# A change to a kernel

A Trainium2 kernel in raw Bass. Each change is traced through the code before it is run; then its result is given, and at the end why.

## The inputs

The reference program's inputs, by name, type and shape:

~~~text
x: float32 [3125, 128]
src: int32 [100000]
dst: int32 [100000]
edge_type_8: int32 [100000]
L0_gnn_weight: float32 [4, 128, 128]
L0_gnn_w_ih: float32 [384, 128]
L0_gnn_w_hh: float32 [384, 128]
L0_gnn_b_ih: float32 [384]
L0_gnn_b_hh: float32 [384]
L1_gnn_W0: float32 [128, 128]
L1_gnn_b0: float32 [128]
L1_gnn_W1: float32 [128, 128]
L1_gnn_b1: float32 [128]
L2_gnn_weight: float32 [8, 128, 128]
L2_gnn_self_weight: float32 [128, 128]
L3_gnn_W_in: float32 [128, 256]
L3_gnn_b_in: float32 [256]
L3_gnn_router_W: float32 [3, 512, 8]
L3_gnn_router_b: float32 [3, 8]
L3_gnn_weak_W: float32 [3, 4, 256, 256]
L3_gnn_weak_b: float32 [3, 4, 256]
L3_gnn_strong_W1: float32 [3, 4, 256, 512]
L3_gnn_strong_b1: float32 [3, 4, 512]
L3_gnn_strong_W2: float32 [3, 4, 512, 256]
L3_gnn_strong_b2: float32 [3, 4, 256]
L3_gnn_conf_W: float32 [3, 256, 1]
L3_gnn_conf_b: float32 [3, 1]
L3_gnn_W_out: float32 [256, 128]
L3_gnn_b_out: float32 [128]
~~~

## The kernel

This version passes the check below. Parts that the changes do not touch are left out, as marked.

~~~python
from contextlib import ExitStack
import numpy as np
import concourse.bass as bass
from concourse import mybir
dt = mybir.dt
F32, F16, BF16, F8 = dt.float32, dt.float16, dt.bfloat16, dt.float8e4
I32, U16, U8 = dt.int32, dt.uint16, dt.uint8
ALU = mybir.AluOpType
ACT = mybir.ActivationFunctionType
AX = mybir.AxisListType
P = 128
BANK = 512
WN = 4
SLOTS = 2
ALIGN = 32
GW = 8
COUNT_MAX = 7
EPS = 1e-5
FIXED = 4096.0
def build_program(nc, x, src, dst, et, g_w, g_ih, g_hh, g_bih, g_bhh, c_w0, c_b0, c_w1, c_b1,
                  r_w, r_self, m_win, m_bin, m_rw, m_rb, m_ww, m_wb, m_w1, m_b1, m_w2, m_b2,
                  m_cw, m_cb, m_wout, m_bout, out):
    N, D = x.shape
    E = src.shape[0]
    NT = -(-N // P)
    NP = NT * P
# ... lines 27 to 37 left out
    CH = [(c, min(BANK, N - c)) for c in range(0, N, BANK)]
    EP = 125
# ... lines 40 to 45 left out
    engines = {"pe": nc.tensor, "dve": nc.vector, "act": nc.scalar, "pool": nc.gpsimd, "sp": nc.sync}
# ... lines 47 to 54 left out
    def need(k, *tokens):
        for t in tokens:
            if t is None:
                continue
            if isinstance(t, list):
                need(k, *t)
                continue
            sem, value = t
            if seen[k].get(sem.name, 0) < value:
                engines[k].wait_ge(sem, value)
                seen[k][sem.name] = value
    slots = {}
    def dma(k, name, out_, in_, **kw):
        if name not in slots:
            slots[name] = [top.enter_context(nc.semaphore(f"dma_{name}")), 0]
        s = slots[name]
        engines[k].dma_start(out_, in_, **kw).then_inc(s[0], 16)
        s[1] += 16
        return s[0], s[1]
    def gather(name, out_, table, idx):
        if name not in slots:
            slots[name] = [top.enter_context(nc.semaphore(f"dma_{name}")), 0]
        s = slots[name]
        nc.gpsimd.indirect_dma_start(out=out_, out_offset=None, in_=table,
                                     in_offset=bass.IndirectOffsetOnAxis(ap=idx, axis=0)).then_inc(s[0], 16)
        s[1] += 16
        return s[0], s[1]
    def V(inst):
        return tick("dve", inst)
    def S(inst):
        return tick("act", inst)
    def G(inst):
        return tick("pool", inst)
    def T(inst):
        return tick("pe", inst)
# ... lines 90 to 92 left out
    def sbuf(ctx, name, shape, dtype):
        made.append(name)
        return ctx.enter_context(nc.sbuf_tensor(f"{name}_{len(made)}", shape, dtype))
    def barrier():
        nc.all_engine_barrier()
    vec, act, pool, pe, sp = nc.vector, nc.scalar, nc.gpsimd, nc.tensor, nc.sync
# ... lines 99 to 105 left out
    invd_row = nc.dram_tensor("invd_row", (N,), F32).ap()
    SUMS = NREL * NP + P
    feat = nc.dram_tensor("features", (NP, D), F32).ap()
    sums = nc.dram_tensor("edge_sums", (SUMS, D), F32).ap()
    degs8 = nc.dram_tensor("type_degrees", (SUMS, D), F32).ap()
# ... lines 111 to 113 left out
    bank = [top.enter_context(nc.psum_tensor(f"bank{i}", [P, BANK], F32)) for i in range(8)]
    A = sbuf(top, "counts", [P, NT, NC], F8)
    ident = sbuf(top, "ident", [P, P], F32)
    ones_bf = sbuf(top, "ones_bf", [P, 1], BF16)
# ... lines 118 to 120 left out
    xn = sbuf(top, "x_nodes", [P, NT, D], F32)
    t_ones = V(vec.memset(ones_f[:], 1.0))
    t_onesb = V(vec.memset(ones_bf[:], 1.0))
    need("pool", t_ones)
    t_ident = G(pool.affine_select(out=ident[:], in_=ones_f[:], compare_op=ALU.is_equal, fill=0.0, base=0,
                                   pattern=[[-1, P]], channel_multiplier=1))
# ... lines 127 to 130 left out
    for i0 in range(0, NT - 1, 4):
        t_x.append(dma("sp", f"x_{i0}", xn[:, i0:i0 + 4, :],
                       x[i0 * P:(i0 + 4) * P, :].rearrange("(i p) f -> p i f", p=P)))
    with scope() as c1:
        thr = sbuf(c1, "thr", [P, WB], F32)
        row = sbuf(c1, "row", [P, WB], I32)
        with scope() as c0:
# ... lines 138 to 140 left out
            ld = [dma("sp", "l" + n, ew[n][:], a.rearrange("(p c) -> p c", p=EP))
# ... lines 142 to 164 left out
            t_lb = dma("sp", "last_in", lastb[:], bass.AP(last_dram.tensor, 0, [[0, P], [1, NLG]]))
# ... lines 166 to 179 left out
        with scope() as c0:
# ... lines 181 to 186 left out
            def v(inst):
                need("dve", V(inst))
# ... lines 189 to 216 left out
            for i in range(3):
                for b in range(WB):
                    for j in range(SLOTS):
# ... lines 220 to 225 left out
                        src_ = bank[k][:, 0:P].rearrange("p (g w) -> p g w", w=GW)
# ... lines 227 to 253 left out
        for g in range(NG):
            q = g % 2
            sc = [scal[:, i, g].rearrange("p j w -> p (j w)")[:, None, :] for i in range(3)]
# ... lines 257 to 269 left out
            for w in range(GW):
# ... lines 271 to 279 left out
                for j in range(SLOTS):
# ... lines 281 to 285 left out
                    t_h = pe.matmul(ho, oh_w[q][:, :, u], oh_c[q][:, :, u], start=(j == 0), stop=(j == SLOTS - 1))
# ... lines 287 to 331 left out
    bank_free = [None] * 8
    scale_tmp = {}
    fast = True
# ... lines 335 to 338 left out
    def sum_all(nm):
        if not fast:
            scatter_sum(nm, sums, [("src", "to_dst")])
    def now(k):
        return done[k], count[k]
    def v(inst):
        t_ = V(inst)
        need("dve", t_)
        return t_
    def s_(inst):
        t_ = S(inst)
        need("act", t_)
# ... lines 351 to 358 stand in the diff
            sq_ = sbuf(c, "ln_sq", [P, NT, D], F32)
            st_ = sbuf(c, "ln_st", [P, 3, NT], F32)
            need("dve", *t_x)
            v(vec.tensor_reduce(st_[:, 0, :], xn[:], axis=AX.X, op=ALU.add))
# ... lines 363 to 380 left out
    def to_feature_rows(ht, hn, width=N):
        toks = []
        for i0 in range(0, NT, 4):
# ... lines 384 to 386 left out
            for i in range(i0, min(i0 + 4, NT)):
                r_ = rows_of(i)
                tt = pe.transpose(bank[k][:, w_:w_ + r_], hn[0:r_, i, :], ident[0:r_, 0:r_])
                w_ += r_
            need("act", T(tt))
# ... lines 392 to 425 stand in the diff
            bank_free[bk] = v(vec.tensor_scalar(h16[0:r_, i0:i0 + n_, :], s3, scale, None, ALU.mult))
            return [bank_free[bk]]
        hi, lo = (h16[0:r_, part, i0:i0 + n_, :] for part in range(2))
        need("act", tok)
        t1_ = S(act.activation(hi, s3, ACT.Copy, scale=scale))
        need("dve", tok, t1_)
        bank_free[bk] = V(vec.scalar_tensor_tensor(lo, s3, scale, hi, ALU.mult, ALU.subtract))
        return [t1_, bank_free[bk]]
# ... lines 434 to 456 left out
    def scatter_sum(nm, target, passes):
# ... lines 458 to 460 left out
        with scope() as c:
# ... lines 462 to 472 left out
            wide_, eq, before, msg, cur, new = (take(P) for _ in range(6))
# ... lines 474 to 488 left out
            need("pool", G(pool.affine_select(out=low[:], in_=ones_f[:], compare_op=ALU.is_gt, fill=0.0, base=0,
                                              pattern=[[-1, P]], channel_multiplier=1)))
            need("pool", G(pool.iota(spare[:], pattern=[[0, 1]], base=NREL * NP, channel_multiplier=1,
                                     allow_small_or_imprecise_dtypes=True)))
            for from_, to_ in passes:
# ... lines 494 to 498 left out
                with nc.Fori(0, ET) as t_:
                    vec.tensor_copy(gi[:], frm[:, bass.ds(t_, 1)]).then_inc(s_dve, 1)
                    vec.tensor_copy(si[:], to[:, bass.ds(t_, 1)]).then_inc(s_dve, 1)
# ... lines 502 to 506 left out
                    pool.indirect_dma_start(out=msg[:], out_offset=None, in_=feat,
                                            in_offset=bass.IndirectOffsetOnAxis(ap=gi[:], axis=0)).then_inc(s_feat, 16)
                    pool.indirect_dma_start(out=cur[:], out_offset=None, in_=target,
                                            in_offset=bass.IndirectOffsetOnAxis(ap=si[:], axis=0)).then_inc(s_sum, 16)
                    pe.wait_ge(s_dve, 4)
                    pe.matmul(bank[0][:, 0:P], wide_[:], ident[:], start=True, stop=True).then_inc(s_pe, 1)
# ... lines 513 to 515 left out
                    vec.tensor_tensor(before[:], eq[:], low[:], ALU.mult).then_inc(s_dve, 1)
                    vec.wait_ge(s_dve, 6)
                    vec.tensor_reduce(rep[:], before[:], axis=AX.X, op=ALU.max).then_inc(s_dve, 1)
                    vec.wait_ge(s_dve, 7)
                    vec.scalar_tensor_tensor(before[:, 0:1], spare[:], sf[:, 0:1], rep[:], ALU.subtract, ALU.mult).then_inc(s_dve, 1)
                    vec.wait_ge(s_dve, 8)
                    vec.tensor_tensor(wi[:], before[:, 0:1], sf[:], ALU.add).then_inc(s_dve, 1)
# ... lines 523 to 527 left out
                    vec.tensor_tensor(new[:], bank[1][:, 0:P], cur[:], ALU.add).then_inc(s_dve, 1)
                    pool.wait_ge(s_dve, 10)
                    pool.indirect_dma_start(out=target, out_offset=bass.IndirectOffsetOnAxis(ap=wi[:], axis=0),
                                            in_=new[:], in_offset=None).then_inc(s_put, 16)
# ... lines 532 to 535 left out
                    pool.dma_reset(range(s_feat.num, s_put.num + 1))
                    for s in loop_sems:
                        pool.sem_clear(s)
# ... lines 539 to 558 stand in the diff
        with scope() as c1:
            nd = sbuf(c1, "nd", [EP, 3, N // EP], F32)
            if fast:
                degs = sbuf(c1, "degs", [1, N], F32)
# ... lines 563 to 586 left out
    def symmetric_steps(ctx):
# ... lines 588 to 592 left out
        for j in range(NT):
# ... lines 594 to 600 left out
            for i0 in range(0, NT, 4):
# ... lines 602 to 604 left out
                for i in range(n_):
                    m = pe.transpose(bank[k][:, i * P:(i + 1) * P], rs[:, (i0 + i) * P:(i0 + i + 1) * P].bitcast(F32), ident[:])
                t_t = T(m)
# ... lines 608 to 613 stand in the diff
        scale_tmp["sym"] = free_cols
        yield
    def step(bg):
        next(bg, None)
    def block_gru():
        with scope() as c:
            hn = sbuf(c, "g_hn", [P, NT, D], F32)
            layer_norm(hn)
            NL = g_w.shape[0]
            h16 = [feature_pair(c, f"g_h16{i}") for i in range(2)]
            ht = sbuf(c, "g_ht", [P, N], F32)
# ... lines 625 to 646 left out
            t_h = split_fixed(h16[0], hn)
            t_ht = to_feature_rows(ht, hn)
# ... lines 649 to 652 left out
            bg = symmetric_steps(c) if fast else iter(())
            BR, BZ, BI, BH, BM, BT = 2, 3, 4, 5, 6, 7
            last_use = {}
            def gate(ci, l, t_agg):
                c_, cw = CH[ci]
                q = ci % 2
                ag, m_, r_, z_, t_, n_ = (buf[b][q][:, 0:cw] for b in ("ag", "m", "r", "z", "t", "n"))
# ... lines 660 to 688 left out
                v(vec.tensor_tensor(t_, t_, z_, ALU.mult))
                last_use[("dve", q)] = t0 = v(vec.tensor_tensor(h_, t_, n_, ALU.add))
                return t0
# ... lines 692 to 717 stand in the diff
    def block_gcn():
        with scope() as c:
            hn = sbuf(c, "c_hn", [P, NT, D], F32)
            layer_norm(hn)
            h16 = feature_pair(c, "c_h16")
# ... lines 723 to 727 left out
            sc = sbuf(c, "c_sc", [P, 4], F32)
            buf = {n_: [sbuf(c, f"c_{n_}{i}", [P, BANK], F32) for i in range(2)] for n_ in ("ag", "t", "o")}
            ld = [dma("sp", "c_w0", w01[0][:], c_w0), dma("sp", "c_w1", w01[1][:], c_w1),
                  dma("act", "c_b0", b01[:, 0:1], c_b0.rearrange("(p a) -> p a", a=1)),
                  dma("act", "c_b1", b01[:, 1:2], c_b1.rearrange("(p a) -> p a", a=1)),
                  dma("sp", "c_dinv", dinv[:], bass.AP(dinv_row.tensor, 0, [[0, P], [1, N]]))]
            t_h = split_fixed(h16, hn)
            for k in ("pe", "act", "dve"):
# ... lines 736 to 745 stand in the diff
                need("act", t_agg[ci], use.get(("ag", q)), use.get(("t", q)))
                bank_free[q] = t0 = S(act.activation(ag, bank[q][:, 0:cw], ACT.Copy, scale=1.0 / FIXED))
                need("pe", t0, bank_free[2 + q])
                use[("ag", q)] = t0 = T(pe.matmul(bank[2 + q][:, 0:cw], w01[0][:], ag, start=True, stop=True))
                need("act", t0)
                bank_free[2 + q] = t0 = S(act.activation(t_, bank[2 + q][:, 0:cw], ACT.Identity, bias=b01[:, 0:1]))
                need("dve", t0)
                use[("t", q)] = v(vec.tensor_tensor(y_, t_, dinv[:, c_:c_ + cw], ALU.mult))
                v(vec.tensor_reduce(mx[:, ci:ci + 1], y_, axis=AX.X, op=ALU.max, apply_absolute_value=True))
# ... lines 755 to 775 stand in the diff
                bank_free[q] = v(vec.scalar_tensor_tensor(ag, bank[q][:, 0:cw], sc[:, 2:3], yt[:, c_:c_ + cw],
                                                          ALU.mult, ALU.add))
                t0 = v(vec.tensor_tensor(ag, ag, dinv[:, c_:c_ + cw], ALU.mult))
                need("pe", t0, bank_free[2 + q])
                use[("ag", q)] = t0 = T(pe.matmul(bank[2 + q][:, 0:cw], w01[1][:], ag, start=True, stop=True))
# ... lines 781 to 791 stand in the diff
            h16 = feature_pair(c, "r_h16")
# ... lines 793 to 904 stand in the diff
        KB = H // P
        NWK, NSG = m_ww.shape[1], m_w1.shape[1]
        NE = NWK + NSG
        FB = m_w1.shape[3] // P
        with scope() as c:
            h2 = sbuf(c, "m_h", [P, NT, H], F32)
            bcast = sbuf(c, "m_bias", [P, NE * H], F32)
            agg = sbuf(c, "m_agg", [P, KB, BANK], F32)
            hT = sbuf(c, "m_hT", [P, KB, BANK], F32)
# ... lines 914 to 919 stand in the diff
            t_prio = G(pool.iota(prio[:], pattern=[[-1, NE]], base=NE, channel_multiplier=0,
                                 allow_small_or_imprecise_dtypes=True))
            t_wo = [dma("act", "m_wo", wout[:], m_wout.rearrange("(k p) o -> p k o", p=P)),
                    dma("act", "m_bo", bout[:], bass.AP(m_bout.tensor, m_bout.offset, [[0, P], [1, D]]))]
            with scope() as c0:
# ... lines 925 to 931 left out
                ld = [dma("act", "m_win", win[:], m_win),
# ... lines 933 to 936 left out
                for i0 in range(0, NT, 4):
# ... lines 938 to 945 left out
                    for k in range(n_):
                        b_ = (i0 + k) % 6
# ... lines 948 to 953 left out
            with scope() as c0:
                h16 = feature_pair(c0, "m_h16", H)
# ... lines 956 to 966 left out
                invd = sbuf(c0, "m_invd", [P, BANK], F32)
# ... lines 968 to 972 left out
                for l in range(NLAY):
                    ld_r = [dma("act", "m_rw", rw[:, :, 0:NE], m_rw[l].rearrange("(k p) e -> p k e", p=P)),
                            dma("act", "m_cw", rw[:, 0:KB, NE:NE + 1], m_cw[l].rearrange("(k p) e -> p k e", p=P), allow_slow_non_contiguous=True),
                            dma("act", "m_rb", rb[:, 0:NE], bass.AP(m_rb.tensor, m_rb.offset + l * NE, [[0, P], [1, NE]])),
                            dma("act", "m_cb", rb[:, NE:NE + 1], bass.AP(m_cb.tensor, m_cb.offset + l, [[0, P], [1, 1]]))]
                    ld_w1 = [dma("sp", f"m_w1{e}", w1[:, e], m_w1[l, e].rearrange("(k p) f -> p k f", p=P)) for e in range(NSG)]
                    ld_b1 = dma("act", "m_b1", b1[:], m_b1[l].rearrange("e (k p) -> p (e k)", p=P), allow_slow_non_contiguous=True)
                    ld_w2 = [dma("sp", f"m_w2{e}", w2[:, e], m_w2[l, e].rearrange("(k p) h -> p k h", p=P)) for e in range(NSG)]
# ... lines 981 to 987 stand in the diff
                    t0 = v(vec.tensor_reduce(sc[0:1, 1:2], bank[6][0:1, 0:P], axis=AX.X, op=ALU.max))
                    need("pe", t0)
                    t0 = T(pe.matmul(bank[7][:, 0:1], ones_f[0:1, :], sc[0:1, 1:2], start=True, stop=True))
# ... lines 991 to 995 left out
                    t_h = []
                    if not fast:
                        t_h = [v(vec.tensor_scalar(h16, h2[:], sc[:, 1:2], None, ALU.mult))]
# ... lines 999 to 1004 left out
                    use = {}
                    t_route = {}
                    t_agg = {}
                    def edges(ci):
# ... lines 1009 to 1015 stand in the diff
                                need("pe", t_h[i // 5])
                                for part in range(2):
                                    m = pe.matmul(bank[kb][:, 0:cw], h16[:, part, i, kb * P:(kb + 1) * P],
# ... lines 1019 to 1043 stand in the diff
                                lhs = (hT if kk < KB else agg)[:, kk % KB, k * P:k * P + r_]
# ... lines 1045 to 1051 stand in the diff
                        l_ = lg[0:R_, 0:n_, 0:NE]
                        v(vec.tensor_tensor(lg_, bank[2][0:R_, 0:n_ * (NE + 1)].rearrange("p (t e) -> p t e", e=NE + 1),
                                            rb[0:R_, None, :].to_broadcast([R_, n_, NE + 1]), ALU.add))
                        bank_free[2] = now("dve")
# ... lines 1056 to 1077 left out
                        g_ = gates[ci % 2][0:R_, 0:n_, :]
# ... lines 1079 to 1084 left out
                    def hidden(ci, e):
                        c_, cw = CH[ci]
                        need("pe", ld_w1[e])
                        need("act", ld_b1)
                        for f in range(FB):
                            b_ = 4 + n_sh[0] % 2
                            s_i = n_sh[0] % NSH
                            n_sh[0] += 1
                            need("pe", bank_free[b_])
                            for kb in range(KB):
                                m = pe.matmul(bank[b_][:, 0:cw], w1[:, e, kb, f * P:(f + 1) * P], agg[:, kb, 0:cw],
                                              start=(kb == 0), stop=(kb == KB - 1))
                            t0 = use["agg"] = T(m)
                            need("act", t0, use.get(("sh", s_i)))
                            bank_free[b_] = t0 = S(act.activation(sh[s_i][:, 0:cw], bank[b_][:, 0:cw], ACT.Relu,
                                                                  bias=b1[:, e * FB + f:e * FB + f + 1]))
                            blk[(e, f)] = (s_i, t0)
# ... lines 1102 to 1108 stand in the diff
                            for f in range(FB):
                                s_i, t0 = blk[(e, f)]
                                need("pe", t0)
                                m = pe.matmul(bank[b_][0:r_, 0:H], sh[s_i][:, k * P:k * P + r_], w2[:, e, f, :],
                                              start=(f == 0), stop=(f == FB - 1))
                            t0 = T(m)
                            for f in range(FB):
                                use[("sh", blk[(e, f)][0])] = t0
                            q = k % 2
                            ge = NWK + e
                            need("dve", t0, t_route[ci])
                            bank_free[b_] = v(vec.tensor_tensor(tmp[q][0:r_, :], bank[b_][0:r_, 0:H],
                                                                bcast[0:r_, ge * H:(ge + 1) * H], ALU.add))
                            use[("g", ci % 2)] = v(vec.scalar_tensor_tensor(
                                h2[0:r_, i, :], tmp[q][0:r_, :], gates[ci % 2][0:r_, k, ge:ge + 1], h2[0:r_, i, :],
# ... lines 1124 to 1130 stand in the diff
                                need("pe", bank_free[b_])
                                for kb in range(KB):
                                    m = pe.matmul(bank[b_][0:r_, :], agg[:, kb, k * P:k * P + r_],
                                                  ww[:, kb, pr * BANK:(pr + 1) * BANK], start=(kb == 0), stop=(kb == KB - 1))
# ... lines 1135 to 1138 left out
                                for x_ in range(BANK // H):
                                    e = pr * (BANK // H) + x_
                                    w_ = wtmp[0:r_, x_ * H:(x_ + 1) * H]
                                    v(vec.tensor_scalar(w_, w_, 0.0, gates[ci % 2][0:r_, k, e:e + 1], ALU.max, ALU.mult))
                                    use[("g", ci % 2)] = v(vec.tensor_tensor(h2[0:r_, i, :], h2[0:r_, i, :], w_, ALU.add))
                    block_sums = [sums, degs8]
                    if not fast:
# ... lines 1146 to 1161 stand in the diff
                xr = xn
                t_x = dma("sp", "unpark", xr[:].rearrange("p i f -> p (i f)"), xpark)
                need("dve", t_x, *t_wo)
                need("pe", *t_wo)
                out_full, out_tail = node_rows(out)
# ... lines 1167 to 1173 stand in the diff
                        for i, k in ts:
                            m = pe.transpose(bank[b_][:, k * P:(k + 1) * P], h2[:, i, kb * P:(kb + 1) * P], ident[:])
                        wd_ = len(ts) * P
# ... lines 1177 to 1179 left out
                    for i, k in ts:
                        r_ = rows_of(i)
                        b_ = 4 + i % 2
# ... lines 1183 to 1191 left out
                    i0, n_ = ts[0][0], len(ts)
# ... lines 1193 to 1217 left out
    with nc.Else():
        count.update(at_branch)
        for n_, s in slots.items():
# ... lines 1221 to 1225 left out
        fast = False
# ... lines 1227 to 1246 left out
~~~

## The check

Each version is built for the chip and then run in the instruction-level simulator with its race detector on. The run must end, and the outputs must be finite and agree with the reference within bounds. A version can fail by a data race, a semaphore race, a deadlock, NaN or inf, wrong values, a read of memory that it has not written, or a refusal by the build. The simulator fills memory that was never written with NaN and refuses most reads of bytes that still belong to an earlier tile.

## Change 1, to the kernel above

~~~diff
--- before.py
+++ after.py
@@ -351,8 +351,8 @@
         return t_
     def rows_of(i):
         return P if i < NT - 1 else TAIL
-    def tiles_of(ci):
-        c, cw = CH[ci]
+    def tiles_of(ch):
+        c, cw = ch
         return [(c // P + k, k) for k in range(-(-cw // P))]
     def layer_norm(hn):
         with scope() as c:
@@ -392,34 +392,39 @@
             bank_free[k] = S(act.activation(ht[:, i0 * P:i0 * P + w_], bank[k][:, 0:w_], ACT.Copy))
             toks.append(bank_free[k])
         return toks[-1]
-    def sum_edges(bk, h16, ci, tok):
+    def sum_edges(bk, h16, ch, tok, before=None, aside=None):
         if not fast:
-            return load_sums(bk, sums, 0, ci)
-        c, cw = CH[ci]
-        need("pe", bank_free[bk], tok)
+            need("pe", *tok.values())
+            return load_sums(bk, sums, 0, ch)
+        c, cw = ch
+        need("pe", bank_free[bk])
         for i in range(NT):
+            if before and i in before:
+                before[i]()
+            need("pe", tok[i])
+            if aside is not None and i % 3 == 2 and cw == BANK:
+                step(aside)
             for part in range(2):
                 m = pe.matmul(bank[bk][:, 0:cw], h16[:, part, i, :], A[:, i, c:c + cw],
                               start=(i == 0 and part == 0), stop=(i == NT - 1 and part == 1))
         return T(m)
-    def node_tiles_to_bank(bk, src_, ci):
-        c, cw = CH[ci]
+    def node_tiles_to_bank(bk, src_, ch):
         need("pe", bank_free[bk])
-        for i, k in tiles_of(ci):
+        for i, k in tiles_of(ch):
             r_ = rows_of(i)
             m = pe.transpose(bank[bk][0:r_, k * P:k * P + P], src_[:, k * P:k * P + r_], ident[:])
         return T(m)
-    def chunk_rows(ci):
-        ts = tiles_of(ci)
-        return rows_of(ts[-1][0]) if len(ts) == 1 else P, ts[0][0], len(ts)
-    def add_to_x(bk, ci, tok):
-        r_, i0, n_ = chunk_rows(ci)
+    def chunk_rows(ch):
+        ts = tiles_of(ch)
+        return rows_of(ts[-1][0]), ts[0][0], len(ts)
+    def add_to_x(bk, ch, tok):
+        r_, i0, n_ = chunk_rows(ch)
         need("dve", tok)
         o = xn[0:r_, i0:i0 + n_, :]
         bank_free[bk] = V(vec.tensor_tensor(o, o, bank[bk][0:r_, 0:n_ * P].rearrange("p (i f) -> p i f", f=D), ALU.add))
         return bank_free[bk]
-    def split_from_bank(bk, h16, ci, tok, scale):
-        r_, i0, n_ = chunk_rows(ci)
+    def split_from_bank(bk, h16, ch, tok, scale):
+        r_, i0, n_ = chunk_rows(ch)
         s3 = bank[bk][0:r_, 0:n_ * P].rearrange("p (i f) -> p i f", f=D)
         if not fast:
             need("dve", tok)
@@ -539,20 +544,19 @@
                     barrier()
             barrier()
     chunk_buf = {}
-    def load_sums(bk, table, r0, ci):
+    def load_sums(bk, table, r0, ch, at_col=0):
         buf_ = chunk_buf["buf"]
-        c_, cw = CH[ci]
         need("sp", chunk_buf.get("free"))
-        R_, i0, n_ = chunk_rows(ci)
+        R_, i0, n_ = chunk_rows(ch)
         a = r0 + i0 * P
         if n_ > 1:
             t0 = dma("sp", "z_chunk", buf_[:, 0:n_, :], table[a:a + n_ * P, :].rearrange("(i p) f -> p i f", p=P))
         else:
             t0 = dma("sp", "z_chunk", buf_[0:R_, 0, :], table[a:a + R_, :])
         need("pe", t0, bank_free[bk])
-        for i, k in tiles_of(ci):
+        for i, k in tiles_of(ch):
             r_ = rows_of(i)
-            m = pe.transpose(bank[bk][:, k * P:k * P + r_], buf_[0:r_, k, :], ident[0:r_, 0:r_])
+            m = pe.transpose(bank[bk][:, at_col + k * P:at_col + k * P + r_], buf_[0:r_, k, :], ident[0:r_, 0:r_])
         chunk_buf["free"] = T(m)
         return chunk_buf["free"]
     def degrees():
@@ -608,6 +612,7 @@
                 need("dve", t_t)
                 o = cs[:, i0:i0 + n_, :].rearrange("p i n -> p (i n)").bitcast(U16)
                 bank_free[k] = V(vec.tensor_tensor(o, o, bank[k][:, 0:n_ * P].bitcast(U16), ALU.add))
+                yield
             free_rows = t_t
             need("sp", bank_free[k])
             free_cols = dma("sp", "sym_o", sdv[:, :, j * P:(j + 1) * P], cs[:])
@@ -692,26 +697,36 @@
             def finish(ci, l, t_new, toks):
                 need("pe", t_new)
                 c_, cw = CH[ci]
-                t0 = node_tiles_to_bank(BT, ht[:, c_:c_ + cw], ci)
+                t0 = node_tiles_to_bank(BT, ht[:, c_:c_ + cw], CH[ci])
                 if l == NL - 1:
-                    add_to_x(BT, ci, t0)
+                    add_to_x(BT, CH[ci], t0)
                 else:
-                    toks += split_from_bank(BT, h16[(l + 1) % 2], ci, t0, FIXED)
+                    t0 = split_from_bank(BT, h16[(l + 1) % 2], CH[ci], t0, FIXED)
+                    toks.update({i: t0 for i, _ in tiles_of(CH[ci])})
+            tok = {i: t_h for i in range(NT)}
+            LC = len(CH) - 1
             for l in range(NL):
-                toks = []
-                cur = h16[l % 2]
-                sum_all(cur)
-                t_agg = {0: sum_edges(0, cur, 0, t_h)}
+                toks = {}
                 new = {}
+                cur, nxt = h16[l % 2], h16[(l + 1) % 2]
+                if l == 0 or not fast:
+                    sum_all(cur)
+                    t_agg = {0: sum_edges(0, cur, CH[0], tok, aside=bg)}
                 for ci in range(len(CH)):
-                    if ci + 1 < len(CH):
-                        t_agg[ci + 1] = sum_edges((ci + 1) % 2, cur, ci + 1, t_h)
+                    if ci < LC:
+                        t_agg[ci + 1] = sum_edges((ci + 1) % 2, cur, CH[ci + 1], tok, aside=bg)
                     new[ci] = gate(ci, l, t_agg[ci])
-                    if ci:
+                    if 0 < ci < LC:
                         finish(ci - 1, l, new[ci - 1], toks)
                     step(bg)
-                finish(len(CH) - 1, l, new[len(CH) - 1], toks)
-                t_h = toks
+                last_two = [lambda c=c: finish(c, l, new[c], toks) for c in (LC - 1, LC)]
+                if fast and l < NL - 1:
+                    t_agg = {0: sum_edges(0, nxt, CH[0], toks, aside=bg, before={
+                        tiles_of(CH[LC - 1])[0][0]: last_two[0], tiles_of(CH[LC])[0][0]: last_two[1]})}
+                else:
+                    last_two[0]()
+                    last_two[1]()
+                tok = toks
             for _ in bg:
                 pass
             barrier()
@@ -736,10 +751,11 @@
                 need(k, *ld)
             use = {}
             sum_all(h16)
-            t_agg = {0: sum_edges(0, h16, 0, t_h)}
+            tok = {i: t_h for i in range(NT)}
+            t_agg = {0: sum_edges(0, h16, CH[0], tok)}
             for ci, (c_, cw) in enumerate(CH):
                 if ci + 1 < len(CH):
-                    t_agg[ci + 1] = sum_edges((ci + 1) % 2, h16, ci + 1, t_h)
+                    t_agg[ci + 1] = sum_edges((ci + 1) % 2, h16, CH[ci + 1], tok)
                 q = ci % 2
                 ag, t_ = buf["ag"][q][:, 0:cw], buf["t"][q][:, 0:cw]
                 y_ = yt[:, c_:c_ + cw]
@@ -755,21 +771,22 @@
             v(vec.tensor_reduce(sc[:, 0:1], mx[:], axis=AX.X, op=ALU.max))
             power_scale(sc[:, 0:1], sc[:, 1:2], sc[:, 2:3], sc[:, 3:4])
             t_h = [(done["pe"], count["pe"])]
-            toks = []
+            toks = {}
             for ci, (c_, cw) in enumerate(CH):
                 q = ci % 2
                 t_ = buf["t"][q][:, 0:cw]
                 need("dve", use.get(("tr", q)))
                 t0 = v(vec.tensor_scalar(t_, yt[:, c_:c_ + cw], sc[:, 1:2], None, ALU.mult))
                 need("pe", t0)
-                t0 = use[("tr", q)] = node_tiles_to_bank(6 + q, t_, ci)
+                t0 = use[("tr", q)] = node_tiles_to_bank(6 + q, t_, CH[ci])
                 need("act", t_h)
-                toks += split_from_bank(6 + q, h16, ci, t0, 1.0)
+                t0 = split_from_bank(6 + q, h16, CH[ci], t0, 1.0)
+                toks.update({i: t0 for i, _ in tiles_of(CH[ci])})
             sum_all(h16)
-            t_agg = {0: sum_edges(0, h16, 0, toks)}
+            t_agg = {0: sum_edges(0, h16, CH[0], toks)}
             for ci, (c_, cw) in enumerate(CH):
                 if ci + 1 < len(CH):
-                    t_agg[ci + 1] = sum_edges((ci + 1) % 2, h16, ci + 1, toks)
+                    t_agg[ci + 1] = sum_edges((ci + 1) % 2, h16, CH[ci + 1], toks)
                 q = ci % 2
                 ag, o_ = buf["ag"][q][:, 0:cw], buf["o"][q][:, 0:cw]
                 need("dve", t_agg[ci], use.get(("ag", q)))
@@ -781,11 +798,14 @@
                 need("act", t0, use.get(("o", q)))
                 bank_free[2 + q] = t0 = S(act.activation(o_, bank[2 + q][:, 0:cw], ACT.Identity, bias=b01[:, 1:2]))
                 need("pe", t0)
-                use[("o", q)] = t0 = node_tiles_to_bank(6 + q, o_, ci)
-                add_to_x(6 + q, ci, t0)
+                use[("o", q)] = t0 = node_tiles_to_bank(6 + q, o_, CH[ci])
+                add_to_x(6 + q, CH[ci], t0)
             barrier()
     def block_relations():
         PT = 5
+        RW = BANK // 2
+        RING = 3
+        CR = [(c, min(RW, N - c)) for c in range(0, N, RW)]
         with scope() as c:
             hn = sbuf(c, "r_hn", [P, NT, D], F32)
             layer_norm(hn)
@@ -793,112 +813,147 @@
             ht = sbuf(c, "r_ht", [P, N], F32)
             wr = sbuf(c, "r_w", [P, NREL, D], F32)
             ws = sbuf(c, "r_ws", [P, D], F32)
-            sel = sbuf(c, "r_sel", [P, 4, P], F32)
-            ones32 = sbuf(c, "r_ones", [P, 32], BF16)
-            wd = [sbuf(c, f"r_wd{i}", [P, PT, BANK], I32) for i in range(2)]
-            f8 = [sbuf(c, f"r_f8{i}", [P, PT, 4 * BANK], F8) for i in range(2)]
-            acc = sbuf(c, "r_acc", [P, 2, BANK], I32)
-            accb = sbuf(c, "r_accb", [P, 2, 4 * BANK], BF16)
-            rd = sbuf(c, "r_rd", [P, BANK], F32)
-            bc = [sbuf(c, f"r_bc{i}", [P, BANK], F32) for i in range(2)]
-            ags = [sbuf(c, f"r_ags{i}", [P, BANK], F32) for i in range(2)]
-            ot = sbuf(c, "r_ot", [P, BANK], F32)
+            wd = [sbuf(c, f"r_wd{i}", [P, PT, RW], I32) for i in range(RING)]
+            f8 = [sbuf(c, f"r_f8{i}", [P, PT, 4 * RW], F8) for i in range(RING)]
+            acc = [sbuf(c, f"r_acc{i}", [P, 2, RW], I32) for i in range(2)]
+            accb = sbuf(c, "r_accb", [P, 2, 4 * RW], BF16)
+            dg = sbuf(c, "r_dg", [P, 2, 4], F32)
+            ags = sbuf(c, "r_ags", [P, 4, RW], F32)
             ld = [dma("sp", "r_wr", wr[:], r_w.rearrange("r i o -> i r o")), dma("sp", "r_ws", ws[:], r_self)]
-            v(vec.memset(ones32[:], 1.0))
-            need("pool", G(pool.memset(sel[:], 0.0)))
-            need("pe", G(pool.affine_select(out=sel[:], in_=sel[:], compare_op=ALU.not_equal, fill=1.0, base=0,
-                                            pattern=[[-32, 4], [0, P]], channel_multiplier=1)))
             t_h = split_fixed(h16, hn)
             t_ht = to_feature_rows(ht, hn)
-            need("pe", t_h, t_ht, now("dve"), *ld)
+            need("pe", t_h, t_ht, t_onesb, now("dve"), *ld)
             if not fast:
                 both = [("src", "to_type_dst"), ("dst", "to_type_src")]
                 scatter_sum(None, degs8, both)
                 scatter_sum(h16, sums, both)
             sdv = sd.rearrange("(i p) n -> p i n", p=P)
-            BD, BO, BX = 4, 6, 7
+            BD, BW, BS = 4, (5, 6), 7
             use = {}
             n_piece = 0
             need("sp", scale_tmp.get("sym"))
-            acc_free = accb_free = rd_free = ot_free = None
-            def relation(ci, h, k, t_sum):
-                q, cw = k % 2, CH[ci][1]
-                need("dve", t_sum, use.get(("ags", q)))
-                bank_free[k] = use[("bc", q)] = t0 = v(vec.scalar_tensor_tensor(
-                    ags[q][:, 0:cw], bank[k][:, 0:cw], 1.0 / FIXED, bc[q][:, 0:cw], ALU.mult, ALU.mult))
-                need("pe", t0)
-                if h == 0 and k == 0:
-                    need("pe", bank_free[BO])
-                use[("ags", q)] = T(pe.matmul(bank[BO][:, 0:cw], wr[:, 2 * k + h, :], ags[q][:, 0:cw],
-                                              start=(h == 0 and k == 0), stop=False))
-            for ci, (c_, cw) in enumerate(CH):
+            later = []
+            def finish_unit(ch, h, t_mm, t_acc, pair, q):
+                c_, cw = ch
+                ts = tiles_of(ch)
+                if fast:
+                    need("act", t_mm, use.get("ags"))
+                    for b in range(2):
+                        bank_free[pair[b]] = t_ags = S(act.activation(
+                            ags[:, 2 * b:2 * b + 2, 0:cw],
+                            bank[pair[b]][:, 0:2 * cw].rearrange("p (k n) -> p k n", k=2), ACT.Copy, scale=1.0 / FIXED))
+                    need("dve", t_acc, use.get("accb"))
+                    use[("acc", q)] = t0 = v(vec.tensor_copy(accb[:, :, 0:4 * cw], acc[q][:, :, 0:cw].bitcast(U8)))
+                    yield
+                    need("pe", t0, bank_free[BD])
+                    for i, t in ts:
+                        r_ = rows_of(i)
+                        for k in range(4):
+                            for g_ in range(2):
+                                m = pe.matmul(bank[BD][0:r_, 4 * t + k:4 * t + k + 1],
+                                              accb[:, g_, 0:4 * cw].rearrange("p (n k) -> p n k", k=4)[:, t * P:t * P + r_, k],
+                                              ones_bf[:, 0:1], start=(g_ == 0), stop=(g_ == 1))
+                    use["accb"] = t0 = T(m)
+                    need("dve", t0, use.get("dg"))
+                    r_, _, n_ = chunk_rows(ch)
+                    bank_free[BD] = v(vec.tensor_scalar(dg[0:r_, 0:n_, :], bank[BD][0:r_, 0:4 * n_].rearrange(
+                        "p (t k) -> p t k", k=4), 1.0, None, ALU.max))
+                else:
+                    need("act", use.get("ags"))
+                    for k in range(4):
+                        t0 = load_sums(pair[k // 2], sums, (2 * k + h) * NP, ch, at_col=(k % 2) * cw)
+                        need("act", t0)
+                        bank_free[pair[k // 2]] = t_ags = S(act.activation(
+                            ags[:, k, 0:cw], bank[pair[k // 2]][:, (k % 2) * cw:(k % 2 + 1) * cw], ACT.Copy, scale=1.0 / FIXED))
+                    need("sp", use.get("dg"))
+                    for i, t in ts:
+                        r_ = rows_of(i)
+                        for k in range(4):
+                            row_ = (2 * k + h) * NP + i * P
+                            need("dve", dma("sp", "r_dg", dg[0:r_, t, k:k + 1], degs8[row_:row_ + r_, 0:1],
+                                            allow_slow_non_contiguous=True))
+                            need("sp", (slots["r_dg"][0], slots["r_dg"][1]))
+                    r_, _, n_ = chunk_rows(ch)
+                    v(vec.tensor_scalar(dg[0:r_, 0:n_, :], dg[0:r_, 0:n_, :], 1.0, None, ALU.max))
+                v(vec.reciprocal(dg[0:r_, 0:n_, :], dg[0:r_, 0:n_, :]))
+                yield
+                need("pe", t_ags)
+                for i, t in ts:
+                    r_ = rows_of(i)
+                    b_ = BW[t]
+                    need("pe", bank_free[b_])
+                    for k in range(4):
+                        m = pe.matmul(bank[b_][0:r_, k * D:(k + 1) * D], ags[:, k, t * P:t * P + r_], wr[:, 2 * k + h, :],
+                                      start=True, stop=True)
+                    use["ags"] = t0 = T(m)
+                    need("dve", t0)
+                    for k in range(4):
+                        use["dg"] = bank_free[b_] = v(vec.scalar_tensor_tensor(
+                            xn[0:r_, i, :], bank[b_][0:r_, k * D:(k + 1) * D], dg[0:r_, t, k:k + 1], xn[0:r_, i, :],
+                            ALU.mult, ALU.add))
+                    yield
+                if h == 0:
+                    need("pe", bank_free[BS])
+                    for i, t in ts:
+                        r_ = rows_of(i)
+                        m = pe.matmul(bank[BS][0:r_, t * D:(t + 1) * D], ht[:, c_ + t * P:c_ + t * P + r_], ws[:],
+                                      start=True, stop=True)
+                    t0 = T(m)
+                    need("dve", t0)
+                    for i, t in ts:
+                        r_ = rows_of(i)
+                        bank_free[BS] = v(vec.tensor_tensor(xn[0:r_, i, :], xn[0:r_, i, :], bank[BS][0:r_, t * D:(t + 1) * D], ALU.add))
+                yield
+            unit = 0
+            tail = iter(())
+            for ch in CR:
+                c_, cw = ch
                 for h in range(2):
+                    pair = (0, 1) if unit % 2 == 0 else (2, 3)
+                    qa = unit % 2
+                    unit += 1
                     if not fast:
-                        for k in range(4):
-                            q = k % 2
-                            t0 = load_sums(7, degs8, (2 * k + h) * NP, ci)
-                            need("dve", t0, use.get(("bc", q)))
-                            bank_free[7] = v(vec.tensor_scalar(bc[q][:, 0:cw], bank[7][:, 0:cw], 1.0, None, ALU.max))
-                            v(vec.reciprocal(bc[q][:, 0:cw], bc[q][:, 0:cw]))
-                            relation(ci, h, k, load_sums(k, sums, (2 * k + h) * NP, ci))
+                        for _ in finish_unit(ch, h, None, None, pair, qa):
+                            pass
                         continue
-                    need("pool", acc_free)
-                    need("pool", G(pool.memset(acc[:], 0)))
-                    for k in range(4):
-                        need("pe", bank_free[k])
+                    need("pool", use.get(("acc", qa)))
+                    need("pool", G(pool.memset(acc[qa][:], 0)))
+                    need("pe", bank_free[pair[0]], bank_free[pair[1]])
                     for p0 in range(0, NT, PT):
-                        q = n_piece % 2
+                        q = n_piece % RING
                         n_piece += 1
                         need("sp", use.get(("wd", q)))
                         t0 = dma("sp", f"r_wd{q}", wd[q][:, :, 0:cw], sdv[:, p0:p0 + PT, c_:c_ + cw])
                         need("dve", t0)
                         t0 = v(vec.tensor_scalar(wd[q][:, :, 0:cw], wd[q][:, :, 0:cw], 4 * h, 0x0F0F0F0F,
                                                  ALU.logical_shift_right, ALU.bitwise_and))
-                        need("dve", use.get(("f8", q)))
-                        t1_ = v(vec.tensor_copy(f8[q][:, :, 0:4 * cw], wd[q][:, :, 0:cw].bitcast(U8), saturate=False))
+                        if p0 == 3 * PT:
+                            need("act", t0, use.get(("f8", q)))
+                            t1_ = S(act.activation(f8[q][:, :, 0:4 * cw], wd[q][:, :, 0:cw].bitcast(U8), ACT.Copy, saturate=False))
+                        else:
+                            need("dve", use.get(("f8", q)))
+                            t1_ = V(vec.tensor_copy(f8[q][:, :, 0:4 * cw], wd[q][:, :, 0:cw].bitcast(U8), saturate=False))
                         need("pool", t0)
                         for i in range(PT):
                             g_ = 0 if p0 + i < 13 else 1
-                            t_p = G(pool.tensor_tensor(acc[:, g_, 0:cw], acc[:, g_, 0:cw], wd[q][:, i, 0:cw], ALU.add))
+                            t_p = G(pool.tensor_tensor(acc[qa][:, g_, 0:cw], acc[qa][:, g_, 0:cw], wd[q][:, i, 0:cw], ALU.add))
                             need("pool", t_p)
                         use[("wd", q)] = [t_p, t1_]
                         need("pe", t1_)
                         for i in range(PT):
                             for part in range(2):
-                                for k in range(4):
-                                    m = pe.matmul(bank[k][:, 0:cw], h16[:, part, p0 + i, :],
-                                                  f8[q][:, i, 0:4 * cw].rearrange("p (n k) -> p n k", k=4)[:, :, k],
+                                f_ = f8[q][:, i, 0:4 * cw].rearrange("p (n k) -> p k n", k=4)
+                                for b in range(2):
+                                    m = pe.matmul(bank[pair[b]][:, 0:2 * cw], h16[:, part, p0 + i, :], f_[:, 2 * b:2 * b + 2, :],
                                                   start=(p0 + i == 0 and part == 0),
                                                   stop=(p0 + i == NT - 1 and part == 1))
                         use[("f8", q)] = t_mm = T(m)
-                    need("dve", t_p, accb_free)
-                    acc_free = v(vec.tensor_copy(accb[:, :, 0:4 * cw], acc[:, :, 0:cw].bitcast(U8)))
-                    need("pe", acc_free, bank_free[BD])
-                    for k in range(4):
-                        for g_ in range(2):
-                            m = pe.matmul(bank[BD][32 * k:32 * k + 32, 0:cw], ones32[:],
-                                          accb[:, g_, 0:4 * cw].rearrange("p (n k) -> p n k", k=4)[:, :, k],
-                                          start=(g_ == 0), stop=(g_ == 1))
-                    accb_free = t0 = T(m)
-                    need("dve", t0, rd_free)
-                    bank_free[BD] = v(vec.tensor_scalar(rd[:, 0:cw], bank[BD][:, 0:cw], 1.0, None, ALU.max))
-                    t0 = v(vec.reciprocal(rd[:, 0:cw], rd[:, 0:cw]))
-                    need("pe", t0)
-                    for k in range(4):
-                        q = k % 2
-                        bb_ = (5, 7)[q]
-                        need("pe", bank_free[bb_])
-                        rd_free = t0 = T(pe.matmul(bank[bb_][:, 0:cw], sel[:, k, :], rd[:, 0:cw], start=True, stop=True))
-                        need("act", t0, use.get(("bc", q)))
-                        bank_free[bb_] = t0 = S(act.activation(bc[q][:, 0:cw], bank[bb_][:, 0:cw], ACT.Copy))
-                        need("dve", t0)
-                        relation(ci, h, k, t_mm)
-                t0 = T(pe.matmul(bank[BO][:, 0:cw], ws[:], ht[:, c_:c_ + cw], start=False, stop=True))
-                need("act", t0, ot_free)
-                bank_free[BO] = t0 = S(act.activation(ot[:, 0:cw], bank[BO][:, 0:cw], ACT.Copy))
-                need("pe", t0)
-                ot_free = t0 = node_tiles_to_bank(BX, ot[:, 0:cw], ci)
-                add_to_x(BX, ci, t0)
+                        next(tail, None)
+                    for _ in tail:
+                        pass
+                    tail = finish_unit(ch, h, t_mm, t_p, pair, qa)
+            for _ in tail:
+                pass
             barrier()
     def block_experts():
         NLAY, H = m_rw.shape[0], m_win.shape[1]
@@ -914,6 +969,7 @@
             rw = sbuf(c, "m_rw", [P, 2 * KB, NE + 1], F32)
             rb = sbuf(c, "m_rb", [P, NE + 1], F32)
             sc = sbuf(c, "m_sc", [P, 4], F32)
+            hmax = sbuf(c, "m_hmax", [P, len(CH)], F32)
             wout = sbuf(c, "m_wo", [P, KB, D], F32)
             bout = sbuf(c, "m_bo", [P, D], F32)
             prio = sbuf(c, "m_prio", [P, NE], F32)
@@ -981,7 +1037,10 @@
                     ld_ww = [dma("sp", f"m_ww{e}", ww[:, :, e * H:(e + 1) * H], m_ww[l, e].rearrange("(k p) h -> p k h", p=P)) for e in range(NWK)]
                     ld_bb = [dma("act", "m_wb", bcast[:, 0:NWK * H], bass.AP(m_wb.tensor, m_wb.offset + l * NWK * H, [[0, P], [1, NWK * H]])),
                              dma("act", "m_b2", bcast[:, NWK * H:NE * H], bass.AP(m_b2.tensor, m_b2.offset + l * NSG * H, [[0, P], [1, NSG * H]]))]
-                    v(vec.tensor_reduce(sc[:, 0:1], h2[:], axis=AX.XY, op=ALU.max, apply_absolute_value=True))
+                    if l == 0:
+                        v(vec.tensor_reduce(sc[:, 0:1], h2[:], axis=AX.XY, op=ALU.max, apply_absolute_value=True))
+                    else:
+                        v(vec.tensor_reduce(sc[:, 0:1], hmax[:], axis=AX.X, op=ALU.max))
                     need("pe", now("dve"), bank_free[6], bank_free[7])
                     t0 = T(pe.transpose(bank[6][0:1, 0:P], sc[:, 0:1], ident[:]))
                     need("dve", t0)
@@ -1009,7 +1068,7 @@
                         c_, cw = CH[ci]
                         for kb in range(KB):
                             if not fast:
-                                t_agg[(ci, kb)] = load_sums(kb, block_sums[kb], 0, ci)
+                                t_agg[(ci, kb)] = load_sums(kb, block_sums[kb], 0, CH[ci])
                                 continue
                             need("pe", bank_free[kb])
                             for i in range(NT):
@@ -1019,25 +1078,29 @@
                                                   A[:, i, c_:c_ + cw], start=(i == 0 and part == 0),
                                                   stop=(i == NT - 1 and part == 1))
                             t_agg[(ci, kb)] = T(m)
-                    def front(ci):
+                    def turn(ci):
                         c_, cw = CH[ci]
-                        ts = tiles_of(ci)
+                        ts = tiles_of(CH[ci])
                         for kb in range(KB):
                             b_ = 2 + kb
-                            need("pe", bank_free[b_], now("dve"))
+                            need("pe", bank_free[b_])
                             for i, k in ts:
                                 m = pe.transpose(bank[b_][:, k * P:(k + 1) * P], h2[:, i, kb * P:(kb + 1) * P], ident[:])
                             need("act", T(m), use.get("hT"))
                             wd_ = len(ts) * P
-                            bank_free[b_] = t_hT = S(act.activation(hT[:, kb, 0:wd_], bank[b_][:, 0:wd_], ACT.Copy))
+                            bank_free[b_] = use["t_hT"] = S(act.activation(hT[:, kb, 0:wd_], bank[b_][:, 0:wd_], ACT.Copy))
                         need("sp", use.get("invd"))
-                        t0 = dma("sp", "invd", invd[:, 0:cw], bass.AP(invd_row.tensor, c_, [[0, P], [1, cw]]))
-                        need("dve", t0, use.get("agg"))
+                        use["t_invd"] = dma("sp", "invd", invd[:, 0:cw], bass.AP(invd_row.tensor, c_, [[0, P], [1, cw]]))
+                    def mean(ci):
+                        c_, cw = CH[ci]
+                        need("dve", use["t_invd"], use.get("agg"))
                         for kb in range(KB):
                             need("dve", t_agg[(ci, kb)])
                             bank_free[kb] = use["invd"] = v(vec.scalar_tensor_tensor(
                                 agg[:, kb, 0:cw], bank[kb][:, 0:cw], sc[:, 2:3], invd[:, 0:cw], ALU.mult, ALU.mult))
-                        need("pe", use["invd"], t_hT, bank_free[2], *ld_r)
+                    def route(ci):
+                        ts = tiles_of(CH[ci])
+                        need("pe", use["invd"], use["t_hT"], bank_free[2], *ld_r)
                         for i, k in ts:
                             r_ = rows_of(i)
                             for kk in range(2 * KB):
@@ -1045,7 +1108,7 @@
                                 m = pe.matmul(bank[2][0:r_, k * (NE + 1):(k + 1) * (NE + 1)], lhs, rw[:, kk, :],
                                               start=(kk == 0), stop=(kk == 2 * KB - 1))
                         use["hT"] = t0 = T(m)
-                        R_, _, n_ = chunk_rows(ci)
+                        R_, _, n_ = chunk_rows(CH[ci])
                         need("dve", t0, *ld_r)
                         need("dve", t_prio)
                         lg_ = lg[0:R_, 0:n_, :]
@@ -1102,7 +1165,7 @@
                     def strong(ci, e):
                         need("pe", ld_w2[e])
                         need("dve", *ld_bb)
-                        for i, k in tiles_of(ci):
+                        for i, k in tiles_of(CH[ci]):
                             r_ = rows_of(i)
                             b_ = 6 + k % 2
                             need("pe", bank_free[b_])
@@ -1124,7 +1187,7 @@
                                 ALU.mult, ALU.add))
                     def weak(ci):
                         need("pe", *ld_ww)
-                        for i, k in tiles_of(ci):
+                        for i, k in tiles_of(CH[ci]):
                             r_ = rows_of(i)
                             for pr in range(NWK * H // BANK):
                                 b_ = 2 + pr % 2
@@ -1146,16 +1209,27 @@
                         for kb in range(KB):
                             scatter_sum(h16[:, :, kb * P:(kb + 1) * P], block_sums[kb], [("src", "to_dst")])
                     edges(0)
+                    turn(0)
+                    mean(0)
                     for ci in range(len(CH)):
-                        front(ci)
+                        more = ci + 1 < len(CH)
+                        route(ci)
                         hidden(ci, 0)
-                        if ci + 1 < len(CH):
+                        if more:
                             edges(ci + 1)
-                        for e in range(NSG):
-                            if e + 1 < NSG:
-                                hidden(ci, e + 1)
-                            strong(ci, e)
+                            turn(ci + 1)
                         weak(ci)
+                        for e in range(1, NSG):
+                            hidden(ci, e)
+                            if e < NSG - 1:
+                                strong(ci, e - 1)
+                        if more:
+                            mean(ci + 1)
+                        strong(ci, NSG - 2)
+                        strong(ci, NSG - 1)
+                        i0, n_ = tiles_of(CH[ci])[0][0], len(tiles_of(CH[ci]))
+                        v(vec.tensor_reduce(hmax[:, ci:ci + 1], h2[:, i0:i0 + n_, :], axis=AX.XY, op=ALU.max,
+                                            apply_absolute_value=True))
                     barrier()
                 barrier()
             with scope() as c0:
@@ -1167,7 +1241,7 @@
                 t_o = []
                 hf = {}
                 for ci in range(len(CH)):
-                    ts = tiles_of(ci)
+                    ts = tiles_of(CH[ci])
                     for kb in range(KB):
                         b_ = 2 + kb
                         need("pe", bank_free[b_])
~~~

### Trace

1. Hunks in order.
 - `tiles_of`, `chunk_rows`, `sum_edges`, `load_sums` and the others take a `(c, cw)` pair. `sum_edges` gains `before` and `aside`; `load_sums` gains `at_col`.
 - `symmetric_steps`: a `yield` after each `i0` group (bank `k`, `cs`).
 - `block_gru`: per-tile tokens; the next layer's chunk 0 sum (bank 0) is fused with the last two `finish` calls (bank 7).
 - `block_gcn`: dictionaries of tokens.
 - `block_relations`: 256-wide chunks, rings of 3 for `wd`/`f8`, pairs of banks (0,1)/(2,3), BD=4, BW=(5,6), BS=7, new `dg`, `ags`, and a deferred `finish_unit`.
 - `block_experts`: `hmax`; `front` split into `turn`, `mean`, `route`; `weak(ci)` moved ahead of every `strong(ci, e)`.

2. Sizes. `range(0, NT - 1, 4)` loads four full tiles each time, so NT-1 is a multiple of 4. PT=5 divides NT, and the split at 13 fits NT=25. `N // EP` with EP=125 gives N=3125, TAIL=53. CH has 7 entries, the last (3072, 53). CR has 13, the last (3072, 53). `rows_of(ts[-1][0])` gives 128 for chunks 0 to 5 and 53 for the last, as the old formula did.

3. GRU tokens. LC=6. The loop calls `finish` for chunks 0 to 4 at ci=1..5, so `toks` holds tiles 0 to 19. Does the fused sum look up a missing tile? `before` has keys 20 and 24. At i=20 `finish(5)` adds tiles 20 to 23, and at i=24 `finish(6)` adds 24, both ahead of `need("pe", tok[i])`. Bank 0 was last used by chunk 6 (6 % 2 = 0), whose `gate` is already issued, so `bank_free[0]` is current. The transposes of `finish` inside the group go to bank 7, another zero region. Closed.

4. The new `yield` in `symmetric_steps`. After it, `need("sp", bank_free[k])` may see a token left by another user of bank `k`. Does that lose the DVE add into `cs`? Any such user first makes PE wait for the old `bank_free[k]`, which is the DVE token, and its own reader waits for PE. The newer token therefore implies the DVE add. The bank numbers `k` are in lines left out; the old call ran with bank `(ci + 1) % 2` still holding an unread sum, so the printed code gives no sign of bank 0 or 1.

5. Relations, bank and buffer reuse. Unit 0 uses banks 0,1; unit 1 uses 2,3; unit 2 returns to 0,1. `finish_unit` of unit 0 runs through `next(tail, None)` during unit 1 and is drained before the next `tail` is set. So `bank_free[0]`, `bank_free[1]` and `use[("acc", 0)]` exist before unit 2 asks. The widest matmul output is 2*256=512 fp32 columns, one bank. `ags` is written by ACT after `use.get("ags")`, the last PE reader. W outputs take 4*128=512 columns.

6. Degree sums. Each column `4 * t + k` of bank 4 gets two consecutive matmuls, g_=0 with start and g_=1 without. The next column's start clears the bits of the bank, not data, as the Trainium skill's PSUM page says, and the earlier column is already complete. DVE reads `[0:r_, 0:4 * n_]`: full chunks write 128 rows and 8 columns; the last writes 53 rows and 4 columns. Nothing unwritten is read. The bytes of `acc` reach at most 13*15=195, exact in bf16.

7. `f8` ring. Piece 3 (p0=15) is converted on ACT after `need("act", t0, use.get(("f8", q)))`; PE waits for `t1_` either way, and the `wd` DMA waits for `[t_p, t1_]`. `V` without a self-wait is safe here because every consumer on another engine waits for `t1_`, and DVE rewrites `f8[q]` or `wd[q]` only after a wait on such a consumer. Whether `activation` takes `saturate=False` is not settled by the printed lines, and the Trainium skill does not say.

8. Space: per partition the relations buffers fall, `wd` from 20480 to 15360 bytes, `f8` likewise, `accb` from 8192 to 4096, and `sel`, `rd`, `bc`, `ot` vanish. `hmax` is 28 bytes.

9. Experts, `hT`, `invd`, `agg`. `turn(ci + 1)` rewrites `hT` after `use["hT"]`, set in `route(ci)`. `invd` is reloaded after `use["invd"]` of `mean(ci)`. `mean(ci + 1)` rewrites `agg` after `use["agg"]`, set by `hidden(ci, NSG-1)`, which follows `route` and `weak` on PE; the Trainium skill's TensorE page says matmuls complete in program order. Closed. `turn` dropped `now("dve")`, but at layer start `need("pe", now("dve"), ...)` covers `h2`, and chunk ci+1 is not yet changed.

10. `sh` slots. The order with NSG=4 is hidden 0, 1, strong 0, hidden 2, strong 1, hidden 3, strong 2, 3. At most two experts are live, as before. `hmax[:, 6:7]` reads all partitions of tile 24; the `l == 0` reduce of `h2[:]` already reads the same bytes. Closed.

11. Moved reader: `bcast`. Its writers are the ACT-queue DMAs `ld_bb` (`m_wb` into `bcast[:, 0:NWK * H]`, `m_b2` into the rest), each with its own semaphore. The printed wait is `need("dve", *ld_bb)` at the head of `strong`. The old order ran all `strong(0, e)` before `weak(0)`, so DVE had waited before the weak biases were needed. Now the order is `route(0)`, `hidden(0, 0)`, `edges(1)`, `turn(1)`, `weak(0)`, and only then `strong`.

12. Does another wait cover it? `route` waits for `*ld_r` on DVE, `hidden` for `ld_b1` on ACT and `ld_w1` on PE, `weak` for `*ld_ww` on PE. All are other semaphores, and completion of these DMAs does not order the bias load: all are issued ahead of it, `ld_w1` and `ld_ww` on SP's queue. The head of `weak` names only `ld_ww`. The bias add between its matmul and the `tensor_scalar` on `w_` falls in lines 1135 to 1138, left out; the `m_wb` half of `bcast` has that as its natural reader. No printed line orders that read after the load. In each layer the semaphore value rises, so layer 0's later wait does not serve layer 1.

13. Weighing. The tile tokens, bank pairs and rings all close. The one access whose covering wait no longer comes first is `weak(0)` reading the weak biases from `bcast` against `m_wb`. The load is issued long before, so in time the bytes would likely be there, and the fault would show as unordered accesses to SBUF. The doubt is a wait for `ld_bb` in the omitted lines, and second the ACT keyword. The forecast is a data race on `bcast`.

Verdict before the run: it fails with a data race (chance of passing: 34 in 100).

### Result

The version failed with a data race.

~~~text
RaceCondition: Single-core race (core 0)
READ(m_bias_107) without proper synchronization with prior op WRITE(m_bias_107) that updates dma_m_wb to 16, but this READ only waited on dma_m_wb >= 0. The prior op is SDMA packets on HWDGE queue of Activation (qActDynamicHW) engines 0,1,2,3,4,5,6,7,8,9,10,11,12,13,14,15 (#19 on engine 0).
Prior Instruction I-19651 : ACT DMACopy out=[dt.float32@m_bias_107_set:[[2048, 128], [1, 1024]]] in=[dt.float32@in_L3_gnn_weak_b_set:[[0, 128], [1, 1024]]] queue=qActDynamicHW mode=Copy oob_is_err=True cce_op=AluOpType.bypass single_packet=False ant_dge_precooked=True  update:S[dma_m_wb]+=16
Current Instruction I-20030 : DVE TensorTensor wait:S[done_pe]>=1334 out=[dt.float32@m_wtmp_131_set:[[512, 128], [1, 512]]] in=[dt.float32@bank2_set:[[512, 128], [1, 512]], dt.float32@m_bias_107_set:[[2048, 128], [1, 512]]] op=AluOpType.add  update:S[done_dve]++1
~~~

## Trying a fix

Steps 11 to 13 found it: I-20030, the DVE add of `bank2` and `m_bias_107` into `m_wtmp_131`, waits only for done_pe >= 1334, with dma_m_wb >= 0, while I-19651 writes 1024 columns of the bias tile. `weak` must wait on DVE for `ld_bb` itself, since its place before `strong` is intended.

~~~diff
--- before.py
+++ after.py
@@ -1188,4 +1188,5 @@
                     def weak(ci):
                         need("pe", *ld_ww)
+                        need("dve", *ld_bb)
                         for i, k in tiles_of(CH[ci]):
                             r_ = rows_of(i)
~~~

DVE now waits for both bias loads of the layer before the first bias add of `weak(0)`, and `need` raises the count again in layer 1. The loads are issued at the layer's start and wait for nothing that `weak` produces, so no cycle arises. No space is added. The remaining risk is a second fault behind the first, in the later experts code or the branch without `fast`; the closed steps on tokens, banks and rings make that less likely. Chance of passing: 84 in 100.

The patched version passed the check.

The pass confirms that the missing DVE wait was the fault and that no other fault stops the check; the patched version was not run on a chip. The patch cures the race and keeps the new order. It orders slightly more than the reported read needs: `*ld_bb` also holds DVE for `m_b2`, where `ld_bb[0]` covers the `m_wb` columns read.

## Why change 1 failed

A read on DVE must be ordered after the load it reads, for instance by a DVE wait for the load's semaphore, or for an increment that another engine makes after it has itself waited for that load. Here the add waited only for PE, and PE's wait on the weight loads says nothing about the bias load. That rests on the Trainium skill's DMA page: only the full count means that the data has landed. Before the change, `strong` took that wait on DVE ahead of `weak`.

On a chip nothing orders the load before the add, so stale biases are possible; with the load issued much earlier they may seldom occur (not run).

The trace in hindsight. The forecast was right. Step 11 decided it by following `need("dve", *ld_bb)` to its new place, and step 12 ruled out the other printed waits.

The result settles the doubt about the omitted bias add: it carried no wait on `dma_m_wb`. The patched version leaves the ACT `saturate=False` call unchanged, so that doubt closes for the check.

`weak` also reads `gates[ci % 2]`, and the `t_route[ci]` wait in `strong` now comes after it. The patched version passed without that wait in `weak`, so the check needed no second line there; the writers of `gates` are in left-out lines. Step 4 rested on left-out bank numbers.

To carry over. When a consumer is moved ahead of a sibling on the same engine, list every wait the sibling performed first, here `*ld_bb` and `t_route[ci]`, and check that the moved consumer still has each one it relied on.
